# A change to a kernel

A Trainium2 kernel in raw Bass. Each change is traced through the code before it is run; then its result is given, and at the end why.

## The inputs

From the reference program:

~~~python
kernel_name = 'mk_decoder_postln_d2_seqx_r8_f597c8'
~~~

The reference program's inputs, by name, type and shape:

~~~text
x: float32 [32, 128, 128]
ctx_1024: float32 [32, 128, 128]
L0_attn_Wq: float32 [128, 2048]
L0_attn_Wk: float32 [128, 2048]
L0_attn_Wv: float32 [128, 2048]
L0_attn_Wo: float32 [2048, 128]
L0_attn_omega: float32 [16, 32]
L0_attn_mu_raw: float32 [16]
L0_attn_sigma_raw: float32 [16]
L0_attn_eta_raw: float32 [16]
L0_attn_gamma_raw: float32 [16]
L0_attn_tau: float32 [16]
L0_attn_nu_raw: float32 [16]
L0_xattn_igate_w: float32 [8, 384]
L0_xattn_igate_b: float32 [8]
L0_xattn_fgate_w: float32 [8, 384]
L0_xattn_fgate_b: float32 [8]
L0_xattn_ln_scale: float32 [128]
L0_ffn_gate_w: float32 [128, 8]
L0_ffn_gate_b: float32 [8]
L0_ffn_sh_w1: float32 [128, 512]
L0_ffn_sh_b1: float32 [512]
L0_ffn_sh_w2: float32 [512, 128]
L0_ffn_sh_b2: float32 [128]
L0_ffn_ew1: float32 [8, 128, 512]
L0_ffn_eb1: float32 [8, 512]
L0_ffn_ew2: float32 [8, 512, 128]
L0_ffn_eb2: float32 [8, 128]
L1_attn_Wqt: float32 [128, 32]
L1_attn_Wkt: float32 [128, 32]
L1_attn_Wqs: float32 [128, 96]
L1_attn_Wks: float32 [128, 96]
L1_attn_Wv: float32 [128, 128]
L1_attn_Wout: float32 [128, 128]
L1_attn_bout: float32 [128]
L1_attn_w_sigma: float32 [1]
L1_xattn_W: float32 [128, 256]
L1_xattn_b: float32 [128]
L1_ffn_gate_w: float32 [8, 128]
L1_ffn_lb_bias: float32 [8]
L1_ffn_expert_gate_w: float32 [8, 64, 128]
L1_ffn_expert_up_w: float32 [8, 64, 128]
L1_ffn_expert_down_w: float32 [8, 128, 64]
L1_ffn_shared_gate_w: float32 [128, 128]
L1_ffn_shared_up_w: float32 [128, 128]
L1_ffn_shared_down_w: float32 [128, 128]
~~~

## The kernel

This version passes the check below. Parts that the changes do not touch are left out, as marked.

~~~python
import math
from contextlib import ExitStack
import concourse.bass as bass
from concourse import mybir
B, N, D = 32, 128, 128
GB = 4
G = B // GB
W = GB * N
H0, DH0 = 16, 64
H1, DH1 = 8, 16
E0, I0 = 8, 512
CH = I0 // 128
E0S = E0 + 1
H2, DH2 = 16, 8
H2T = H2 // 4
E1, I1 = 8, 64
PAIRS = E1 * I1 // 128
BLK = PAIRS + 1
NEG = -1.0e30
LNS = 6
def decoder(nc, a, out, x5_scratch, x5T_scratch):
    fp32, bf16 = mybir.dt.float32, mybir.dt.bfloat16
    ALU = mybir.AluOpType
    ACT = mybir.ActivationFunctionType
    X = mybir.AxisListType.X
    with ExitStack() as ctx:
        def sb(name, *shape, dtype=fp32):
            return ctx.enter_context(nc.sbuf_tensor(name, list(shape), dtype))
        def sem(name):
            return ctx.enter_context(nc.semaphore(name))
        bank = [ctx.enter_context(nc.psum_tensor(f"bank{i}", [128, W], fp32)) for i in range(8)]
        def prob_T_bank(h):
            return 6 if h < H0 - 2 else h - (H0 - 2)
        def rows(ap, d=D):
            return ap[:, 0:GB * d].rearrange("p (b d) -> p b d", b=GB)
        work = sb("work", 128, 24 * W)
        wk = [work[:, i * W:(i + 1) * W] for i in range(24)]
        streamed = ("x_row", "x_T", "ctx_row", "ctx_T")
        phase2 = ("w_g1", "w_u1", "w_d1", "sel2")
        res = {name: sb("sb_" + name, *a[name].shape) for name in a
               if name not in streamed + phase2 + ("dist", "tramp", "wvT0", "wo0", "sel24")}
# ... lines 42 to 47 left out
        ident, dist, mask_ij, mask_ji, tramp, cols = (res[k] for k in
                                                      ("ident", "dist", "mask_ij", "mask_ji", "tramp", "cols"))
        sgn, top_rows, low_rows, ones_col, half_col = (cols[:, i:i + 1] for i in range(5))
# ... lines 51 to 53 left out
        table_space = sb("table_space", 128, 6 * H0 * N)
        cosT, sinT, dec, dec_inv, wgt, bias_t = (
            table_space[:, i * H0 * N:(i + 1) * H0 * N].rearrange("p (h n) -> p h n", h=H0) for i in range(6))
        x5T_all, x5_all = (table_space[:, i * G * W:(i + 1) * G * W].rearrange("p (g n) -> p g n", g=G)
                           for i in range(2))
        late, at = {}, 2 * G * W
# ... lines 60 to 71 left out
        ang, turns, red = (work[:, i * W:(i + 4) * W].rearrange("p (h n) -> p h n", h=H0) for i in (12, 16, 20))
        x_row, x_T, ctx_T = sb("x_row", 128, GB, D), sb("x_T", 128, W), sb("ctx_T", 128, W)
# ... lines 74 to 79 left out
        nrm = sb("nrm", 128, 2, 8)
        negmax = sb("negmax", 128, 2, GB)
# ... lines 82 to 98 left out
        loaded, loaded_first, tables, par_a, par_v = (sem(n) for n in (
            "loaded", "loaded_first", "tables", "par_a", "par_v"))
        in_x, in_ctx = sem("in_x"), sem("in_ctx")
        chain_v, chain_a = sem("chain_v"), sem("chain_a")
        q_proj, k_proj, v_proj = sem("q_proj"), sem("k_proj"), sem("v_proj")
        q_parts, k_parts, qk_rot = sem("q_parts"), sem("k_parts"), sem("qk_rot")
        squares, norms, norms_sb, diag_done = sem("squares"), sem("norms"), sem("norms_sb"), sem("diag_done")
        v_sb, score, maha, log_done = sem("v_sb"), sem("score"), sem("maha"), sem("log_done")
        logits, exped, prob, prob_T, prob_T_sb = (sem(n) for n in
                                                  ("logits", "exped", "prob", "prob_T", "prob_T_sb"))
# ... lines 109 to 138 left out
            def group_of(name, g):
                return a[name][bass.ds(g, 1)].rearrange("g p n -> (g p) n")
            def load_context(g):
                sp.wait_ge(stored, g * 32 + 16)
                sp.wait_ge(ln_out, g * LNS + 1)
                sp.dma_start(ctx_T[:], group_of("ctx_T", g)).then_inc(in_ctx, 16)
                sp.dma_start(wk[23][:], group_of("ctx_row", g)).then_inc(in_ctx, 16)
# ... lines 146 to 168 left out
        def _(dve):
            v = nc.vector
            count = [0]
            def link(ins):
                count[0] += 1
                ins.then_inc(chain_v, 1)
                dve.wait_ge(chain_v, count[0])
            def restart():
                dve.sem_clear(chain_v)
                count[0] = 0
# ... lines 179 to 208 left out
            PI = 3.1415925
            for h in range(H0):
                last = v.tensor_scalar(ang[:, h], tramp[:], res["freq"][:, h:h + 1], None, ALU.mult)
            link(last)
            dve.wait_ge(par_a, 3)
            link(v.tensor_tensor(bias_t[:], dec[:], dec_inv[:], ALU.mult))
            link(v.tensor_scalar(bias_t[:], bias_t[:], -1.0, 2.0, ALU.mult, ALU.add))
# ... lines 216 to 226 left out
            link(v.tensor_scalar(red, red, PI, -PI, ALU.min, ALU.max))
            v.tensor_scalar(turns, red, math.pi / 2, -2 * math.pi, ALU.is_gt, ALU.mult).then_inc(par_v, 1)
            dve.wait_ge(par_v, 4)
            link(v.scalar_tensor_tensor(turns, red, math.pi / 2, turns, ALU.add, ALU.add))
            v.tensor_scalar(turns, turns, PI, -PI, ALU.min, ALU.max).then_inc(par_v, 1)
            link(v.reciprocal(rnu, nu))
            link(v.tensor_scalar(rnu, rnu, -2.0, None, ALU.mult))
# ... lines 234 to 237 left out
            v.memset(gate[6][:], 1.0)
            dve.wait_ge(par_a, 4)
            for h in range(H0):
                last = v.scalar_tensor_tensor(wgt[:, h], dec[:, h], rnu[:, h:h + 1], wgt[:, h], ALU.mult, ALU.mult)
            link(last)
            mask_b = mask_ij[:].unsqueeze(1).broadcast_to([128, H0, N])
            link(v.scalar_tensor_tensor(bias_t[:], bias_t[:], -0.5 * DH0, mask_b, ALU.mult, ALU.add))
            dve.wait_ge(loaded, 16 * len(rest))
            v.tensor_copy(sel24[:], res["sel24"])
            v.tensor_tensor(res["gate_w"][:, 1], res["gate_w"][:, 1], res["gate_w"][:, 2], ALU.add)
            dve.wait_ge(par_a, 6)
            v.tensor_scalar(sinT[:], sinT[:], sgn, None, ALU.mult).then_inc(tables, 1)
            dve.wait_ge(tables, 1)
            dve.sem_inc(ln_out, 1)
            def norm(g, i, src, dst, stats=ln_stats, rs=ln_rstd, per=LNS, done=None):
                for b in range(GB):
                    last = v.bn_stats(st[:, b, :], src[:, b])
                link(last)
                for b in range(GB):
                    last = v.bn_aggr(mv[:, b, :], st[:, b, :])
                last.then_inc(stats, 1)
                dve.wait_ge(rs, g * per + i + 1)
                for b in range(GB):
                    last = v.tensor_scalar(dst[:, b], src[:, b], mv[:, b, 0:1], rstd[:, b:b + 1],
                                           ALU.subtract, ALU.mult)
                last.then_inc(done, 1)
            def bc(m):
                return m.unsqueeze(2).broadcast_to([128, m.shape[1], 8])
            def top2(p, oh1, oh2, m1, m2, t, r):
                rk = rank.unsqueeze(1).broadcast_to([128, m1.shape[1], 8])
                for oh, m in ((oh1, m1), (oh2, m2)):
                    q = p if oh is oh1 else t
                    link(v.tensor_reduce(m, q, X, ALU.max))
                    link(v.tensor_tensor(oh, q, bc(m), ALU.is_equal))
                    link(v.tensor_tensor(oh, oh, rk, ALU.mult))
                    link(v.tensor_reduce(r, oh, X, ALU.max))
                    link(v.tensor_tensor(oh, rk, bc(r), ALU.is_equal))
                    if oh is oh1:
                        link(v.scalar_tensor_tensor(t, oh, -4.0, p, ALU.mult, ALU.add))
            with dve.Fori(0, G) as g:
                restart()
                bc_h = lambda t, h: t[:, h].unsqueeze(1).broadcast_to([128, GB, N])
                half = ((slice(0, DH0), slice(DH0, 128)), (slice(DH0, 128), slice(0, DH0)))
                for s in range(H0 + 5):
                    h = s - 5
                    if 0 <= h < H0:
                        dve.wait_ge(exped, g * H0 + h + 1)
                        if h >= 2:
                            dve.wait_ge(prob, g * H0 + h - 1)
                        v.reciprocal(rsum[:, h % 2, :], esum[:, h % 4, :]).then_inc(sums_inv, 1)
                    if s < H0:
                        for i, sm, dn in ((0, q_proj, q_parts), (2, k_proj, k_parts)):
                            src = bank[i // 2]
                            if s > 0:
                                dve.wait_ge(qk_rot, g * 2 * H0 + 2 * s - 1 + i // 2)
                            dve.wait_ge(sm, g * H0 + s + 1)
                            v.tensor_tensor(rows(wk[i]), rows(src), bc_h(cosT, s), ALU.mult)
                            for o, p in half:
                                last = v.tensor_tensor(rows(wk[i + 1][o]), rows(src[p]),
                                                       sinT[o, s].unsqueeze(1).broadcast_to([DH0, GB, N]), ALU.mult)
                            last.then_inc(dn, 1)
                    h = s - 2
                    if 0 <= h < H0:
                        M = rows(wk[(11, 21)[h % 2]])
                        dve.wait_ge(norms_sb, g * H0 + h + 1)
                        dve.wait_ge(score, g * H0 + h + 1)
                        for b in range(GB):
                            last = v.scalar_tensor_tensor(M[:, b], dec_inv[:, h], nrm[:, h % 2, 4 + b:5 + b],
                                                          rows(bank[4 + h % 2])[:, b], ALU.mult, ALU.add)
                        link(last)
                        v.scalar_tensor_tensor(M, M, 0.0, bc_h(wgt, h), ALU.min, ALU.mult).then_inc(maha, 1)
                    h = s - 3
                    if 0 <= h < H0:
                        dve.wait_ge(log_done, g * H0 + h + 1)
                        if h > 0:
                            dve.wait_ge(exped, g * H0 + h)
                        link(v.scalar_tensor_tensor(rows(wk[12]), rows(wk[(11, 21)[h % 2]]), coef[:, h:h + 1],
                                                    bc_h(bias_t, h), ALU.mult, ALU.add))
                        v.tensor_reduce(negmax[:, h % 2, :], rows(wk[12]), X, ALU.max,
                                        negate=True).then_inc(logits, 1)
# ... lines 318 to 432 left out
                for s in range(H2):
                    dve.wait_ge(s2, g * H2 + s + 1)
                    S = rows(bank[4 + s % 2])
# ... lines 436 to 515 left out
        def _(act):
            count = [0]
            def link(ins):
                count[0] += 1
                ins.then_inc(chain_a, 1)
                act.wait_ge(chain_a, count[0])
            def restart():
                act.sem_clear(chain_a)
                count[0] = 0
            def fn(o, i, f, **k):
                return nc.scalar.activation(o, i, f, **k)
# ... lines 527 to 529 left out
            link(fn(p_abs[:], p_abs[:], ACT.Exp))
            fn(p_abs[:], p_abs[:], ACT.Ln, bias=1.0).then_inc(par_a, 1)
            fn(p_sig[:], par[:, 80:97], ACT.Exp, scale=-1.0).then_inc(par_a, 1)
            act.wait_ge(par_v, 2)
            link(fn(dec_inv[:], dec[:], ACT.Exp, scale=-1.0))
            fn(dec[:], dec[:], ACT.Exp).then_inc(par_a, 1)
            act.wait_ge(par_v, 3)
            link(fn(bias_t[:], bias_t[:], ACT.Ln))
            fn(wgt[:], bias_t[:], ACT.Exp, scale=-1.0).then_inc(par_a, 1)
            act.wait_ge(par_v, 4)
            fn(sinT[:], red, ACT.Sin).then_inc(par_a, 1)
            act.wait_ge(par_v, 5)
            fn(cosT[:], turns, ACT.Sin).then_inc(par_a, 1)
            act.preload_act_table_set("natural_log_exp_and_others")
            for c in range(4):
                act.wait_ge(fold, c + 1)
                fn(vo[:, 4 * c:4 * c + 4].rearrange("p h d -> p (h d)"), bank[c][:], ACT.Copy).then_inc(fold_sb, 1)
            def norm(g, i, stats=ln_stats, rs=ln_rstd, per=LNS):
                act.wait_ge(stats, g * per + i + 1)
                link(fn(ln_t[:], mv[:, :, 1], ACT.Ln, bias=res["cols"][:, 5:6]))
                fn(rstd[:], ln_t[:], ACT.Exp, scale=-0.5).then_inc(rs, 1)
            def to_T(g, i, src_bank):
                act.wait_ge(act_tr, g * 5 + i + 1)
                fn(act_T[:], src_bank[:], ACT.Copy).then_inc(act_T_sb, 1)
            with act.Fori(0, G) as g:
                restart()
                for s in range(H0 + 7):
                    h = s - 4
                    if 0 <= h < H0:
                        act.wait_ge(logits, g * H0 + h + 1)
                        if h >= 3:
                            act.wait_ge(prob_T, g * H0 + h - 2)
                        P = rows(wk[13 + h % 3])
                        for b in range(GB):
                            last = fn(P[:, b], rows(wk[12])[:, b], ACT.Exp, bias=negmax[:, h % 2, b:b + 1],
                                      accum_out=esum[:, h % 4, b:b + 1])
                        last.then_inc(exped, 1)
                    h = s - 1
                    if 0 <= h < H0:
                        act.wait_ge(qk_rot, g * 2 * H0 + 2 * h + 2)
                        fn(wk[8][:], wk[4 + h % 2][:], ACT.Square)
                        fn(wk[9][:], wk[6 + h % 2][:], ACT.Square).then_inc(squares, 1)
                    h = s - 5
                    if 0 <= h < H0:
                        act.wait_ge(v_proj, g * H0 + h + 1)
                        if h >= 3:
                            act.wait_ge(head_out, g * H0 + h - 2)
                        fn(wk[16 + h % 3][:], bank[2][:], ACT.Copy).then_inc(v_sb, 1)
                    h = s - 6
                    if 0 <= h < H0:
                        act.wait_ge(prob_T, g * H0 + h + 1)
                        if h >= 2:
                            act.wait_ge(head_out, g * H0 + h - 1)
                        fn(wk[19 + h % 2][:], bank[prob_T_bank(h)][:], ACT.Copy).then_inc(prob_T_sb, 1)
                    h = s - 1
                    if 0 <= h < H0:
                        act.wait_ge(norms, g * H0 + h + 1)
                        fn(nrm[:, h % 2, :], bank[3][:, 0:8], ACT.Copy).then_inc(norms_sb, 1)
                    h = s - 2
                    if 0 <= h < H0:
                        act.wait_ge(maha, g * H0 + h + 1)
                        fn(wk[(11, 21)[h % 2]][:], wk[(11, 21)[h % 2]][:], ACT.Ln, bias=1.0).then_inc(log_done, 1)
                norm(g, 0)
                to_T(g, 0, bank[4])
                act.wait_ge(gate_v, g + 1)
                link(fn(gate[1][:], gate[0][:], ACT.Exp))
                fn(gate[1][:], gate[1][:], ACT.Ln, bias=res["cols"][0:8, 6:7]).then_inc(gate_a, 1)
                for h in range(H1):
                    act.wait_ge(arg_done, g * H1 + h + 1)
                    fn(wk[h % 2][:], wk[h % 2][:], ACT.Exp).then_inc(dmat, 1)
                act.wait_ge(gate_T, g + 1)
                fn(eM[:].rearrange("p b h -> p (b h)"), bank[0][:, 0:GB * H1], ACT.Exp, scale=-1.0).then_inc(gate_eM, 1)
                norm(g, 1)
                norm(g, 2)
                to_T(g, 1, bank[6])
                act.wait_ge(rt_v, g + 1)
                fn(rt[4][:], rt[3][:], ACT.Exp).then_inc(rt_a, 1)
                for e in range(E0S):
                    for c in range(CH):
# ... lines 609 to 641 left out
            with act.Fori(0, G) as g:
                restart()
                for p in range(BLK):
                    if p == PAIRS:
                        act.wait_ge(selT_ps, g + 2)
                        fn(selT[:], bank[6][0:8, :], ACT.Copy).then_inc(selT_sb, 1)
                    act.wait_ge(gate_proj, g * BLK + p + 1)
                    if p >= 2:
# ... lines 650 to 654 left out
        def _(pool):
            q = nc.gpsimd
            pool.wait_ge(loaded_first, 16 * len(for_tables))
            pool.wait_ge(loaded, 16 * len(rest))
            with pool.Fori(0, G) as g:
                for name, tile in (("x_T", x_T[:]), ("x_row", x_row[:].rearrange("p b d -> p (b d)"))):
                    q.dma_start(tile, a[name][bass.ds(g, 1)].rearrange("g p n -> (g p) n")).then_inc(in_x, 16)
                for s in range(H0 + 5):
                    if s < H0:
                        pool.wait_ge(q_parts, g * H0 + s + 1)
                        if s >= 2:
                            pool.wait_ge(score, g * H0 + s - 1)
                        q.tensor_tensor(wk[4 + s % 2][:], wk[0][:], wk[1][:], ALU.add).then_inc(qk_rot, 1)
                    h = s - 1
                    if 0 <= h < H0:
                        pool.wait_ge(norms_sb, g * H0 + h + 1)
                        if h >= 2:
                            pool.wait_ge(score, g * H0 + h - 1)
                        q.tensor_tensor(rows(wk[(22, 10)[h % 2]]), ident[:].unsqueeze(1).broadcast_to([128, GB, N]),
                                        nrm[:, h % 2, 0:4].unsqueeze(2).broadcast_to([128, GB, N]),
                                        ALU.mult).then_inc(diag_done, 1)
                    if s < H0:
                        pool.wait_ge(k_parts, g * H0 + s + 1)
                        q.tensor_tensor(wk[6 + s % 2][:], wk[2][:], wk[3][:], ALU.add).then_inc(qk_rot, 1)
                    h = s - 5
                    if 0 <= h < H0:
                        pool.wait_ge(sums_inv, g * H0 + h + 1)
                        P = rows(wk[13 + h % 3])
                        q.tensor_tensor(P, P, rsum[:, h % 2, :].unsqueeze(2).broadcast_to([128, GB, N]),
                                        ALU.mult).then_inc(prob, 1)
                pool.wait_ge(in_ctx, g * 32 + 32)
                for h in range(H1):
                    if h >= 2:
                        pool.wait_ge(qk1, g * H1 + h - 1)
                    q.tensor_tensor(wk[2 + h % 2][:], ctx_T[:], head_mask1[:, h:h + 1].broadcast_to([128, W]),
                                    ALU.mult).then_inc(ctx_masked, 1)
                pool.wait_ge(ln_out, g * LNS + 4)
                q.tensor_tensor(rows(wk[10]), act_row[1][:],
                                res["b_sh"][:].unsqueeze(1).broadcast_to([128, GB, D]), ALU.add).then_inc(xb_done, 1)
                pool.wait_ge(xb_done, g * 2 + 1)
                q.tensor_tensor(rows(wk[10]), rows(wk[10]), act_row[1][:], ALU.add).then_inc(xb_done, 1)
                for h in range(H2):
                    pool.wait_ge(kv2_sb, g * 2 + 1)
                    if h >= 2:
                        pool.wait_ge(s2, g * H2 + h - 1)
                    q.tensor_tensor(wk[2 + h % 2][:], wk[1][:], head_mask2[:, h:h + 1].broadcast_to([128, W]),
                                    ALU.mult).then_inc(k2_masked, 1)
# ... lines 702 to 711 left out
        def _(pe):
            def mm(o, l, r, start=True, stop=True):
                return nc.tensor.matmul(o, l, r, start=start, stop=stop, skip_group_check=True)
            def transposes(dst, src, sem_out):
                for b in range(GB):
                    last = nc.tensor.transpose(rows(dst)[:, b], src[:, b], ident[:])
                last.then_inc(sem_out, 1)
            pe.wait_ge(loaded_first, 16 * len(for_tables))
            pe.wait_ge(loaded, 16 * len(rest))
            for c in range(4):
                for h in range(4 * c, 4 * c + 4):
# ... lines 723 to 725 left out
            with pe.Fori(0, G) as g:
                pe.wait_ge(in_x, g * 32 + 32)
                def scores_of(h, g=g):
                    pe.wait_ge(diag_done, g * H0 + h + 1)
                    if h >= 2:
                        pe.wait_ge(maha, g * H0 + h - 1)
                    S = bank[4 + h % 2]
                    mm(S[:], dec[:, h], wk[(22, 10)[h % 2]][:], stop=False)
                    for b in range(GB):
                        last = mm(rows(S)[:, b], rows(wk[4 + h % 2])[:, b], rows(wk[6 + h % 2])[:, b],
                                  start=False)
                    last.then_inc(score, 1)
                def values_of(h, g=g):
                    if h > 0:
                        pe.wait_ge(v_sb, g * H0 + h)
                    for b in range(GB):
                        last = mm(rows(bank[2])[:, b], rows(x_T)[:, b], vo[:, h], start=b == 0)
                    last.then_inc(v_proj, 1)
                def norms_of(h, g=g):
                    pe.wait_ge(squares, g * H0 + h + 1)
                    if h > 0:
                        pe.wait_ge(norms_sb, g * H0 + h)
                    for b in range(GB):
                        mm(bank[3][:, b:b + 1], rows(wk[9])[:, b], half_col, start=b == 0)
                        last = mm(bank[3][:, 4 + b:5 + b], rows(wk[8])[:, b], half_col, start=False)
                    last.then_inc(norms, 1)
                def transpose_probs(h, g=g):
                    pe.wait_ge(prob, g * H0 + h + 1)
                    if h < H0 - 2 and h > 0:
                        pe.wait_ge(prob_T_sb, g * H0 + h)
                    if h == H0 - 2:
                        pe.wait_ge(k_parts, g * H0 + H0)
                    transposes(bank[prob_T_bank(h)], rows(wk[13 + h % 3]), prob_T)
                def add_head(h, g=g):
                    pe.wait_ge(prob_T_sb, g * H0 + h + 1)
                    pe.wait_ge(v_sb, g * H0 + h + 1)
                    for b in range(GB):
                        last = mm(rows(bank[7])[:, b], rows(wk[19 + h % 2])[:, b], rows(wk[16 + h % 3])[:, b],
                                  start=h == 0 and b == 0, stop=h == H0 - 1)
                    last.then_inc(head_out, 1)
                for s in range(H0 + 7):
                    if s < H0:
                        if s > 0:
                            pe.wait_ge(q_parts, g * H0 + s)
                        mm(bank[0][:], res["wq0"][:, s], x_T[:]).then_inc(q_proj, 1)
                        if s > 0:
                            pe.wait_ge(k_parts, g * H0 + s)
                        mm(bank[1][:], res["wk0"][:, s], x_T[:]).then_inc(k_proj, 1)
                    tail = s >= H0
                    if tail and s - 1 < H0:
                        norms_of(s - 1)
                    if 0 <= s - 2 < H0:
                        scores_of(s - 2)
                    if tail and s - 6 < H0:
                        transpose_probs(s - 6)
                    if 0 <= s - 5 < H0:
                        values_of(s - 5)
                    if 0 <= s - 7:
                        add_head(s - 7)
                    if not tail and 0 <= s - 6:
                        transpose_probs(s - 6)
                    if not tail and 0 <= s - 1:
                        norms_of(s - 1)
# ... lines 789 to 793 left out
                pe.wait_ge(act_T_sb, g * 5 + 1)
                mm(bank[0][0:40, :], gw[:, 0], act_T[:], start=False).then_inc(gates, 1)
                def gate_columns(dst, src, sem_out):
                    for b in range(GB):
                        last = mm(dst[:, b * H1:b * H1 + H1], src[:, b * N:b * N + N], ident[0:8, 0:8], start=b == 0)
                    last.then_inc(sem_out, 1)
# ... lines 800 to 924 left out
            def transpose_choices(k):
                pe.wait_ge(sel_here, k)
                for b in range(GB):
                    last = nc.tensor.transpose(bank[6][0:8, b * N:b * N + N], sel[:, b], ident[:])
                last.then_inc(selT_ps, 1)
# ... lines 930 to 954 left out
def layouts(inp):
# ... lines 956 to 958 left out
    def row_groups(x):
        return c(x.reshape(G, GB, N, D).transpose(0, 2, 1, 3).reshape(G, N, W))
    def T_groups(x):
        return c(x.reshape(G, GB, N, D).transpose(0, 3, 1, 2).reshape(G, D, W))
    def tile(v):
        return c(np.tile(v.reshape(1, -1), (128, 1)))
    def heads(w, parts):
        r = w.reshape(D, 2, H0, DH0)
        return c(np.stack([r[:, p] for p in parts], 2).reshape(D, H0, len(parts) * DH0))
    def spread(i_gate, f_gate, shape):
        r = np.zeros((40,) + shape[1:], i_gate.dtype)
        r[0:8], r[32:40] = i_gate.reshape(shape), f_gate.reshape(shape)
        return r
    i = np.arange(128)
    f32 = np.float32
    cols = np.zeros((128, 40), f32)
    cols[:, 0] = np.where((i < 64) == (i % 64 < 32), -1, 1)
    cols[:, 1], cols[:, 2] = i < H2T * DH2, i >= H2T * DH2
    cols[:, 3], cols[:, 4], cols[:, 5], cols[:, 6] = 1, -0.5, 1e-5, 1
# ... lines 978 to 981 left out
    a = dict(
        x_row=row_groups(f["x"]), x_T=T_groups(f["x"]),
        ctx_row=row_groups(f["ctx_1024"]), ctx_T=T_groups(f["ctx_1024"]),
        ident=np.eye(128, dtype=f32),
# ... lines 986 to 988 left out
        tramp=c(np.tile(i.astype(f32), (128, 1))),
        cols=cols,
# ... lines 991 to 993 left out
        freq=c(np.tile(f["L0_attn_omega"].T, (4, 1))),
        wq0=heads(f["L0_attn_Wq"], (0, 1)), wk0=heads(f["L0_attn_Wk"], (0, 1)),
# ... lines 996 to 1022 left out
def kernel(**inputs):
# ... lines 1024 to 1028 left out
    aps = {k: nc.dram_tensor("in_" + k, v.shape, fp32, kind="ExternalInput").ap() for k, v in arrays.items()}
    out = nc.dram_tensor("out", (B, N, D), fp32, kind="ExternalOutput").ap()
    x5 = nc.dram_tensor("x5_scratch", (G, 128, W), fp32, kind="Internal").ap()
    x5T = nc.dram_tensor("x5T_scratch", (G, 128, W), fp32, kind="Internal").ap()
# ... lines 1033 to 1036 left out
~~~

## The check

Each version is built for the chip and then run in the instruction-level simulator with its race detector on. The run must end, and the outputs must be finite and agree with the reference within bounds. A version can fail by a data race, a semaphore race, a deadlock, NaN or inf, wrong values, a read of memory that it has not written, or a refusal by the build. The simulator fills memory that was never written with NaN and refuses most reads of bytes that still belong to an earlier tile. The race detector takes semaphore waits and drains, with what follows from them, as order. Queue order serves between TensorE's matmuls and transposes, except in the row-tile case below; on another engine it does not order a compute instruction's write after an earlier compute instruction's read, whatever the distance. It also counts as data races, when nothing orders them, two engines on one PSUM bank and 32-partition quadrant, reads included; two matmuls from different row tiles of one tiling mode into one bank and quadrant; and two Pool instructions in which different Q7 cores both read or both write the same 16 partitions, the cores being counted from each operand's start partition. A wait on an engine's compute instruction covers its earlier compute instructions. Most reads of SBUF or PSUM bytes last written under another tensor's name are refused, padding included.

## Change 1, to the kernel above

~~~diff
--- before.py
+++ after.py
@@ -7,6 +7,7 @@
 G = B // GB
 W = GB * N
 H0, DH0 = 16, 64
+HP = H0 // 2
 H1, DH1 = 8, 16
 E0, I0 = 8, 512
 CH = I0 // 128
@@ -28,7 +29,9 @@
             return ctx.enter_context(nc.sbuf_tensor(name, list(shape), dtype))
         def sem(name):
             return ctx.enter_context(nc.semaphore(name))
-        bank = [ctx.enter_context(nc.psum_tensor(f"bank{i}", [128, W], fp32)) for i in range(8)]
+        pair_bank = ctx.enter_context(nc.psum_tensor("pair_bank", [128, 2, W], fp32))
+        bank = ([pair_bank[:, 0], pair_bank[:, 1]]
+                + [ctx.enter_context(nc.psum_tensor(f"bank{i}", [128, W], fp32)) for i in range(2, 8)])
         def prob_T_bank(h):
             return 6 if h < H0 - 2 else h - (H0 - 2)
         def rows(ap, d=D):
@@ -47,13 +50,17 @@
         rest = [name for name in res if name not in for_tables]
         ident, dist, mask_ij, mask_ji, tramp, cols = (res[k] for k in
                                                       ("ident", "dist", "mask_ij", "mask_ji", "tramp", "cols"))
-        sgn, top_rows, low_rows, ones_col, half_col = (cols[:, i:i + 1] for i in range(5))
+        sgn, top_rows, low_rows, ones_col = (cols[:, i:i + 1] for i in range(4))
+        neg_sgn = cols[:, 7:8]
         head_mask1 = cols[:, 8:16]
         head_mask2 = cols[:, 16:32]
         rank = cols[:, 32:40]
-        table_space = sb("table_space", 128, 6 * H0 * N)
-        cosT, sinT, dec, dec_inv, wgt, bias_t = (
-            table_space[:, i * H0 * N:(i + 1) * H0 * N].rearrange("p (h n) -> p h n", h=H0) for i in range(6))
+        table_space = sb("table_space", 128, 4 * H0 * N + 3 * HP * N)
+        dec, dec_inv, wgt, bias_t = (
+            table_space[:, i * H0 * N:(i + 1) * H0 * N].rearrange("p (h n) -> p h n", h=H0) for i in range(4))
+        at = 4 * H0 * N
+        cosT = table_space[:, at:at + HP * N].rearrange("p (h n) -> p h n", h=HP)
+        sin2 = table_space[:, at + HP * N:at + 3 * HP * N].rearrange("p (s h n) -> p s h n", s=2, h=HP)
         x5T_all, x5_all = (table_space[:, i * G * W:(i + 1) * G * W].rearrange("p (g n) -> p g n", g=G)
                            for i in range(2))
         late, at = {}, 2 * G * W
@@ -69,7 +76,18 @@
         p_sig = sb("p_sig", 128, H0 + 1)
         p_col = sb("p_col", 128, 7, H0)
         q_scale = sb("q_scale", 128, 1)
-        ang, turns, red = (work[:, i * W:(i + 4) * W].rearrange("p (h n) -> p h n", h=H0) for i in (12, 16, 20))
+        ang, turns, red = (work[:, i * W:(i + 2) * W].rearrange("p (h n) -> p h n", h=HP) for i in (12, 16, 20))
+        def two(i):
+            return work[:, i * W:(i + 2) * W].rearrange("p (r n) -> p r n", r=2)
+        by_cos, by_sin = two(0), two(2)
+        q_rot, k_rot = [two(4), two(6)], [two(8), two(10)]
+        sq = [two(12), two(14)]
+        M0 = [wk[16 + i] for i in range(4)]
+        diag = [wk[20], wk[21]]
+        norm_row = wk[22][:, 0:2 * N]
+        attn_space = sb("attn_space", 128, 5, W)
+        v_head = [attn_space[:, i] for i in range(3)]
+        prob_head = [attn_space[:, 3 + i] for i in range(2)]
         x_row, x_T, ctx_T = sb("x_row", 128, GB, D), sb("x_T", 128, W), sb("ctx_T", 128, W)
         v1 = sb("v1", 128, GB, H1, DH1 + 1)
         act_row = [sb(f"act_row{i}", 128, GB, D) for i in range(2)]
@@ -77,7 +95,7 @@
         resid = rows(wk[21])
         st, mv = sb("st", 128, GB, 6), sb("mv", 128, GB, 2)
         ln_t, rstd = sb("ln_t", 128, GB), sb("rstd", 128, GB)
-        nrm = sb("nrm", 128, 2, 8)
+        nrm = sb("nrm", 128, 2, 2, 4, 2)
         negmax = sb("negmax", 128, 2, GB)
         esum = sb("esum", 128, 4, GB)
         rsum = sb("rsum", 128, 2, GB)
@@ -100,9 +118,9 @@
             "loaded", "loaded_first", "tables", "par_a", "par_v"))
         in_x, in_ctx = sem("in_x"), sem("in_ctx")
         chain_v, chain_a = sem("chain_v"), sem("chain_a")
-        q_proj, k_proj, v_proj = sem("q_proj"), sem("k_proj"), sem("v_proj")
-        q_parts, k_parts, qk_rot = sem("q_parts"), sem("k_parts"), sem("qk_rot")
-        squares, norms, norms_sb, diag_done = sem("squares"), sem("norms"), sem("norms_sb"), sem("diag_done")
+        proj, v_proj, parts, rot = sem("proj"), sem("v_proj"), sem("parts"), sem("rot")
+        squares, norm_rows, norm_rows_sb, norm_cols, norms_sb, diag_done = (sem(n) for n in (
+            "squares", "norm_rows", "norm_rows_sb", "norm_cols", "norms_sb", "diag_done"))
         v_sb, score, maha, log_done = sem("v_sb"), sem("score"), sem("maha"), sem("log_done")
         logits, exped, prob, prob_T, prob_T_sb = (sem(n) for n in
                                                   ("logits", "exped", "prob", "prob_T", "prob_T_sb"))
@@ -207,7 +225,7 @@
             MAGIC, C1, C2 = 12582912.0, 6.28125, 0.0019350051879882812
             C3 = 2 * math.pi - C1 - C2
             PI = 3.1415925
-            for h in range(H0):
+            for h in range(HP):
                 last = v.tensor_scalar(ang[:, h], tramp[:], res["freq"][:, h:h + 1], None, ALU.mult)
             link(last)
             dve.wait_ge(par_a, 3)
@@ -246,7 +264,8 @@
             v.tensor_copy(sel24[:], res["sel24"])
             v.tensor_tensor(res["gate_w"][:, 1], res["gate_w"][:, 1], res["gate_w"][:, 2], ALU.add)
             dve.wait_ge(par_a, 6)
-            v.tensor_scalar(sinT[:], sinT[:], sgn, None, ALU.mult).then_inc(tables, 1)
+            link(v.tensor_scalar(sin2[:, 0], sin2[:, 1], sgn, None, ALU.mult))
+            v.tensor_scalar(sin2[:, 1], sin2[:, 1], neg_sgn, None, ALU.mult).then_inc(tables, 1)
             dve.wait_ge(tables, 1)
             dve.sem_inc(ln_out, 1)
             def norm(g, i, src, dst, stats=ln_stats, rs=ln_rstd, per=LNS, done=None):
@@ -277,44 +296,46 @@
             with dve.Fori(0, G) as g:
                 restart()
                 bc_h = lambda t, h: t[:, h].unsqueeze(1).broadcast_to([128, GB, N])
-                half = ((slice(0, DH0), slice(DH0, 128)), (slice(DH0, 128), slice(0, DH0)))
-                for s in range(H0 + 5):
-                    h = s - 5
+                for s in range(H0 + 8):
+                    if s < H0:
+                        p = s // 2
+                        dve.wait_ge(proj, g * H0 + s + 1)
+                        if s > 0:
+                            dve.wait_ge(rot, g * H0 + s)
+                        R_I = pair_bank[:].rearrange("p r (b n) -> p (r b) n", b=GB)
+                        v.tensor_tensor(by_cos.rearrange("p r (b n) -> p (r b) n", b=GB), R_I,
+                                        cosT[:, p].unsqueeze(1).broadcast_to([128, 2 * GB, N]), ALU.mult)
+                        v.tensor_tensor(by_sin.rearrange("p r (b n) -> p r b n", b=GB),
+                                        pair_bank[:, ::-1].rearrange("p r (b n) -> p r b n", b=GB),
+                                        sin2[:, :, p].unsqueeze(2).broadcast_to([128, 2, GB, N]),
+                                        ALU.mult).then_inc(parts, 1)
+                    h = s - 6
                     if 0 <= h < H0:
                         dve.wait_ge(exped, g * H0 + h + 1)
                         if h >= 2:
                             dve.wait_ge(prob, g * H0 + h - 1)
                         v.reciprocal(rsum[:, h % 2, :], esum[:, h % 4, :]).then_inc(sums_inv, 1)
-                    if s < H0:
-                        for i, sm, dn in ((0, q_proj, q_parts), (2, k_proj, k_parts)):
-                            src = bank[i // 2]
-                            if s > 0:
-                                dve.wait_ge(qk_rot, g * 2 * H0 + 2 * s - 1 + i // 2)
-                            dve.wait_ge(sm, g * H0 + s + 1)
-                            v.tensor_tensor(rows(wk[i]), rows(src), bc_h(cosT, s), ALU.mult)
-                            for o, p in half:
-                                last = v.tensor_tensor(rows(wk[i + 1][o]), rows(src[p]),
-                                                       sinT[o, s].unsqueeze(1).broadcast_to([DH0, GB, N]), ALU.mult)
-                            last.then_inc(dn, 1)
-                    h = s - 2
+                    h = s - 4
                     if 0 <= h < H0:
-                        M = rows(wk[(11, 21)[h % 2]])
-                        dve.wait_ge(norms_sb, g * H0 + h + 1)
-                        dve.wait_ge(score, g * H0 + h + 1)
-                        for b in range(GB):
-                            last = v.scalar_tensor_tensor(M[:, b], dec_inv[:, h], nrm[:, h % 2, 4 + b:5 + b],
-                                                          rows(bank[4 + h % 2])[:, b], ALU.mult, ALU.add)
+                        p, c = h // 2, h % 2
+                        M = rows(M0[h % 4])
+                        dve.wait_ge(norms_sb, g * HP + p + 1)
+                        dve.wait_ge(score, g * HP + p + 1)
+                        if h >= 4:
+                            dve.wait_ge(prob_T, g * H0 + h - 3)
+                        for b in range(GB):
+                            last = v.scalar_tensor_tensor(M[:, b], dec_inv[:, h], nrm[:, p % 2, c, b // 2, b % 2:b % 2 + 1],
+                                                          rows(bank[4 + c])[:, b], ALU.mult, ALU.add)
                         link(last)
                         v.scalar_tensor_tensor(M, M, 0.0, bc_h(wgt, h), ALU.min, ALU.mult).then_inc(maha, 1)
-                    h = s - 3
+                    h = s - 5
                     if 0 <= h < H0:
+                        M = rows(M0[h % 4])
                         dve.wait_ge(log_done, g * H0 + h + 1)
-                        if h > 0:
-                            dve.wait_ge(exped, g * H0 + h)
-                        link(v.scalar_tensor_tensor(rows(wk[12]), rows(wk[(11, 21)[h % 2]]), coef[:, h:h + 1],
-                                                    bc_h(bias_t, h), ALU.mult, ALU.add))
-                        v.tensor_reduce(negmax[:, h % 2, :], rows(wk[12]), X, ALU.max,
-                                        negate=True).then_inc(logits, 1)
+                        if h >= 2:
+                            dve.wait_ge(exped, g * H0 + h - 1)
+                        link(v.scalar_tensor_tensor(M, M, coef[:, h:h + 1], bc_h(bias_t, h), ALU.mult, ALU.add))
+                        v.tensor_reduce(negmax[:, h % 2, :], M, X, ALU.max, negate=True).then_inc(logits, 1)
                 dve.wait_ge(head_out, g * H0 + H0)
                 link(v.tensor_tensor(resid, rows(bank[7]), x_row[:], ALU.add))
                 dve.wait_ge(in_ctx, g * 32 + 32)
@@ -537,7 +558,7 @@
             link(fn(bias_t[:], bias_t[:], ACT.Ln))
             fn(wgt[:], bias_t[:], ACT.Exp, scale=-1.0).then_inc(par_a, 1)
             act.wait_ge(par_v, 4)
-            fn(sinT[:], red, ACT.Sin).then_inc(par_a, 1)
+            fn(sin2[:, 1], red, ACT.Sin).then_inc(par_a, 1)
             act.wait_ge(par_v, 5)
             fn(cosT[:], turns, ACT.Sin).then_inc(par_a, 1)
             act.preload_act_table_set("natural_log_exp_and_others")
@@ -553,42 +574,44 @@
                 fn(act_T[:], src_bank[:], ACT.Copy).then_inc(act_T_sb, 1)
             with act.Fori(0, G) as g:
                 restart()
-                for s in range(H0 + 7):
-                    h = s - 4
+                for s in range(H0 + 8):
+                    h = s - 6
                     if 0 <= h < H0:
                         act.wait_ge(logits, g * H0 + h + 1)
-                        if h >= 3:
-                            act.wait_ge(prob_T, g * H0 + h - 2)
-                        P = rows(wk[13 + h % 3])
-                        for b in range(GB):
-                            last = fn(P[:, b], rows(wk[12])[:, b], ACT.Exp, bias=negmax[:, h % 2, b:b + 1],
+                        M = rows(M0[h % 4])
+                        for b in range(GB):
+                            last = fn(M[:, b], M[:, b], ACT.Exp, bias=negmax[:, h % 2, b:b + 1],
                                       accum_out=esum[:, h % 4, b:b + 1])
                         last.then_inc(exped, 1)
-                    h = s - 1
-                    if 0 <= h < H0:
-                        act.wait_ge(qk_rot, g * 2 * H0 + 2 * h + 2)
-                        fn(wk[8][:], wk[4 + h % 2][:], ACT.Square)
-                        fn(wk[9][:], wk[6 + h % 2][:], ACT.Square).then_inc(squares, 1)
-                    h = s - 5
+                    if s < H0:
+                        act.wait_ge(parts, g * H0 + s + 1)
+                        if s >= 2:
+                            act.wait_ge(norm_rows, g * HP + s // 2)
+                        fn(sq[s % 2], pair_bank[:], ACT.Square).then_inc(squares, 1)
+                    p = s // 2 - 1
+                    if s % 2 == 0 and 0 <= p < HP:
+                        act.wait_ge(norm_rows, g * HP + p + 1)
+                        fn(norm_row, bank[3][:, 0:2 * N], ACT.Copy).then_inc(norm_rows_sb, 1)
+                    h = s - 7
                     if 0 <= h < H0:
                         act.wait_ge(v_proj, g * H0 + h + 1)
                         if h >= 3:
                             act.wait_ge(head_out, g * H0 + h - 2)
-                        fn(wk[16 + h % 3][:], bank[2][:], ACT.Copy).then_inc(v_sb, 1)
-                    h = s - 6
+                        fn(v_head[h % 3], bank[2][:], ACT.Copy).then_inc(v_sb, 1)
+                    if s % 2 == 0 and 0 <= p < HP:
+                        act.wait_ge(norm_cols, g * HP + p + 1)
+                        fn(nrm[:, p % 2], bank[3][:, 2 * N:4 * N].rearrange("p (i c w) -> p w c i", i=2, c=4)[:, 0:2],
+                           ACT.Copy).then_inc(norms_sb, 1)
+                    h = s - 7
                     if 0 <= h < H0:
                         act.wait_ge(prob_T, g * H0 + h + 1)
                         if h >= 2:
                             act.wait_ge(head_out, g * H0 + h - 1)
-                        fn(wk[19 + h % 2][:], bank[prob_T_bank(h)][:], ACT.Copy).then_inc(prob_T_sb, 1)
-                    h = s - 1
-                    if 0 <= h < H0:
-                        act.wait_ge(norms, g * H0 + h + 1)
-                        fn(nrm[:, h % 2, :], bank[3][:, 0:8], ACT.Copy).then_inc(norms_sb, 1)
-                    h = s - 2
+                        fn(prob_head[h % 2], bank[prob_T_bank(h)][:], ACT.Copy).then_inc(prob_T_sb, 1)
+                    h = s - 4
                     if 0 <= h < H0:
                         act.wait_ge(maha, g * H0 + h + 1)
-                        fn(wk[(11, 21)[h % 2]][:], wk[(11, 21)[h % 2]][:], ACT.Ln, bias=1.0).then_inc(log_done, 1)
+                        fn(M0[h % 4], M0[h % 4], ACT.Ln, bias=1.0).then_inc(log_done, 1)
                 norm(g, 0)
                 to_T(g, 0, bank[4])
                 act.wait_ge(gate_v, g + 1)
@@ -659,29 +682,29 @@
             with pool.Fori(0, G) as g:
                 for name, tile in (("x_T", x_T[:]), ("x_row", x_row[:].rearrange("p b d -> p (b d)"))):
                     q.dma_start(tile, a[name][bass.ds(g, 1)].rearrange("g p n -> (g p) n")).then_inc(in_x, 16)
-                for s in range(H0 + 5):
+                for s in range(H0 + 6):
                     if s < H0:
-                        pool.wait_ge(q_parts, g * H0 + s + 1)
-                        if s >= 2:
-                            pool.wait_ge(score, g * H0 + s - 1)
-                        q.tensor_tensor(wk[4 + s % 2][:], wk[0][:], wk[1][:], ALU.add).then_inc(qk_rot, 1)
-                    h = s - 1
-                    if 0 <= h < H0:
-                        pool.wait_ge(norms_sb, g * H0 + h + 1)
-                        if h >= 2:
-                            pool.wait_ge(score, g * H0 + h - 1)
-                        q.tensor_tensor(rows(wk[(22, 10)[h % 2]]), ident[:].unsqueeze(1).broadcast_to([128, GB, N]),
-                                        nrm[:, h % 2, 0:4].unsqueeze(2).broadcast_to([128, GB, N]),
-                                        ALU.mult).then_inc(diag_done, 1)
-                    if s < H0:
-                        pool.wait_ge(k_parts, g * H0 + s + 1)
-                        q.tensor_tensor(wk[6 + s % 2][:], wk[2][:], wk[3][:], ALU.add).then_inc(qk_rot, 1)
-                    h = s - 5
+                        p = s // 2
+                        pool.wait_ge(parts, g * H0 + s + 1)
+                        if p >= 2:
+                            pool.wait_ge(score, g * HP + p - 1)
+                        q.tensor_tensor((q_rot, k_rot)[s % 2][p % 2], by_cos, by_sin, ALU.add).then_inc(rot, 1)
+                    h = s - 6
                     if 0 <= h < H0:
                         pool.wait_ge(sums_inv, g * H0 + h + 1)
-                        P = rows(wk[13 + h % 3])
+                        P = rows(M0[h % 4])
                         q.tensor_tensor(P, P, rsum[:, h % 2, :].unsqueeze(2).broadcast_to([128, GB, N]),
                                         ALU.mult).then_inc(prob, 1)
+                    p = s // 2 - 1
+                    if s % 2 == 0 and 0 <= p < HP:
+                        pool.wait_ge(norms_sb, g * HP + p + 1)
+                        if p >= 1:
+                            pool.wait_ge(score, g * HP + p)
+                        for c in range(2):
+                            k_norm = nrm[:, p % 2, c, 2:4].rearrange("p c i -> p (c i)")
+                            q.tensor_tensor(rows(diag[c]), ident[:].unsqueeze(1).broadcast_to([128, GB, N]),
+                                            k_norm.unsqueeze(2).broadcast_to([128, GB, N]),
+                                            ALU.mult).then_inc(diag_done, 1)
                 pool.wait_ge(in_ctx, g * 32 + 32)
                 for h in range(H1):
                     if h >= 2:
@@ -725,15 +748,19 @@
             pe.wait_ge(fold_sb, 4)
             with pe.Fori(0, G) as g:
                 pe.wait_ge(in_x, g * 32 + 32)
-                def scores_of(h, g=g):
-                    pe.wait_ge(diag_done, g * H0 + h + 1)
-                    if h >= 2:
-                        pe.wait_ge(maha, g * H0 + h - 1)
-                    S = bank[4 + h % 2]
-                    mm(S[:], dec[:, h], wk[(22, 10)[h % 2]][:], stop=False)
+                def scores_of(p, g=g):
+                    pe.wait_ge(diag_done, g * H0 + 2 * p + 2)
+                    pe.wait_ge(rot, g * H0 + 2 * p + 2)
+                    if p >= 1:
+                        pe.wait_ge(maha, g * H0 + 2 * p)
+                    for c in range(2):
+                        mm(bank[4 + c][:], dec[:, 2 * p + c], diag[c][:], stop=False)
                     for b in range(GB):
-                        last = mm(rows(S)[:, b], rows(wk[4 + h % 2])[:, b], rows(wk[6 + h % 2])[:, b],
-                                  start=False)
+                        for r in range(2):
+                            for c in range(2):
+                                rr = slice(c * DH0, c * DH0 + DH0)
+                                last = mm(rows(bank[4 + c])[:, b], rows(q_rot[p % 2][rr, r])[:, b],
+                                          rows(k_rot[p % 2][rr, r])[:, b], start=False)
                     last.then_inc(score, 1)
                 def values_of(h, g=g):
                     if h > 0:
@@ -741,51 +768,58 @@
                     for b in range(GB):
                         last = mm(rows(bank[2])[:, b], rows(x_T)[:, b], vo[:, h], start=b == 0)
                     last.then_inc(v_proj, 1)
-                def norms_of(h, g=g):
-                    pe.wait_ge(squares, g * H0 + h + 1)
-                    if h > 0:
-                        pe.wait_ge(norms_sb, g * H0 + h)
-                    for b in range(GB):
-                        mm(bank[3][:, b:b + 1], rows(wk[9])[:, b], half_col, start=b == 0)
-                        last = mm(bank[3][:, 4 + b:5 + b], rows(wk[8])[:, b], half_col, start=False)
-                    last.then_inc(norms, 1)
+                def norm_rows_of(p, g=g):
+                    pe.wait_ge(squares, g * H0 + 2 * p + 2)
+                    if p > 0:
+                        pe.wait_ge(norms_sb, g * HP + p)
+                    for r in range(2):
+                        for c in range(4):
+                            last = mm(bank[3][32 * c:32 * c + 32, 0:2 * N], res["norm_sel"][:],
+                                      sq[c // 2][:, r, (c % 2) * 2 * N:(c % 2) * 2 * N + 2 * N], start=r == 0, stop=r == 1)
+                    last.then_inc(norm_rows, 1)
+                def norm_cols_of(p, g=g):
+                    pe.wait_ge(norm_rows_sb, g * HP + p + 1)
+                    for i in range(2):
+                        last = nc.tensor.transpose(bank[3][:, (2 + i) * N:(3 + i) * N], norm_row[:, i * N:i * N + N],
+                                                   ident[:])
+                    last.then_inc(norm_cols, 1)
                 def transpose_probs(h, g=g):
                     pe.wait_ge(prob, g * H0 + h + 1)
                     if h < H0 - 2 and h > 0:
                         pe.wait_ge(prob_T_sb, g * H0 + h)
                     if h == H0 - 2:
-                        pe.wait_ge(k_parts, g * H0 + H0)
-                    transposes(bank[prob_T_bank(h)], rows(wk[13 + h % 3]), prob_T)
+                        pe.wait_ge(parts, g * H0 + H0)
+                        pe.wait_ge(squares, g * H0 + H0)
+                    transposes(bank[prob_T_bank(h)], rows(M0[h % 4]), prob_T)
                 def add_head(h, g=g):
                     pe.wait_ge(prob_T_sb, g * H0 + h + 1)
                     pe.wait_ge(v_sb, g * H0 + h + 1)
                     for b in range(GB):
-                        last = mm(rows(bank[7])[:, b], rows(wk[19 + h % 2])[:, b], rows(wk[16 + h % 3])[:, b],
+                        last = mm(rows(bank[7])[:, b], rows(prob_head[h % 2])[:, b], rows(v_head[h % 3])[:, b],
                                   start=h == 0 and b == 0, stop=h == H0 - 1)
                     last.then_inc(head_out, 1)
-                for s in range(H0 + 7):
+                for s in range(H0 + 8):
                     if s < H0:
                         if s > 0:
-                            pe.wait_ge(q_parts, g * H0 + s)
-                        mm(bank[0][:], res["wq0"][:, s], x_T[:]).then_inc(q_proj, 1)
-                        if s > 0:
-                            pe.wait_ge(k_parts, g * H0 + s)
-                        mm(bank[1][:], res["wk0"][:, s], x_T[:]).then_inc(k_proj, 1)
-                    tail = s >= H0
-                    if tail and s - 1 < H0:
-                        norms_of(s - 1)
-                    if 0 <= s - 2 < H0:
-                        scores_of(s - 2)
-                    if tail and s - 6 < H0:
-                        transpose_probs(s - 6)
-                    if 0 <= s - 5 < H0:
-                        values_of(s - 5)
-                    if 0 <= s - 7:
-                        add_head(s - 7)
-                    if not tail and 0 <= s - 6:
-                        transpose_probs(s - 6)
-                    if not tail and 0 <= s - 1:
-                        norms_of(s - 1)
+                            pe.wait_ge(parts, g * H0 + s)
+                            pe.wait_ge(squares, g * H0 + s)
+                        w = (res["wq0"], res["wk0"])[s % 2][:, s // 2].rearrange("p (r m) -> p r m", r=2)
+                        mm(pair_bank[:, 0], w[:, 0], x_T[:])
+                        mm(pair_bank[:, 1], w[:, 1], x_T[:]).then_inc(proj, 1)
+                    p = (s - 3) // 2
+                    if s % 2 == 1 and 0 <= p < HP:
+                        scores_of(p)
+                    if 0 <= s - 7 < H0:
+                        values_of(s - 7)
+                    if 0 <= s - 8:
+                        add_head(s - 8)
+                    p = s // 2 - 1
+                    if s % 2 == 0 and 0 <= p < HP:
+                        norm_cols_of(p)
+                    if 0 <= s - 7 < H0:
+                        transpose_probs(s - 7)
+                    if s % 2 == 1 and s < H0:
+                        norm_rows_of(s // 2)
                 pe.wait_ge(in_ctx, g * 32 + 32)
                 gw = res["gate_w"]
                 mm(bank[0][0:40, :], gw[:, 1], ctx_T[:], stop=False)
@@ -962,9 +996,8 @@
         return c(x.reshape(G, GB, N, D).transpose(0, 3, 1, 2).reshape(G, D, W))
     def tile(v):
         return c(np.tile(v.reshape(1, -1), (128, 1)))
-    def heads(w, parts):
-        r = w.reshape(D, 2, H0, DH0)
-        return c(np.stack([r[:, p] for p in parts], 2).reshape(D, H0, len(parts) * DH0))
+    def pairs(w):
+        return c(w.reshape(D, 2, HP, 2 * DH0).transpose(0, 2, 1, 3).reshape(D, HP, 4 * DH0))
     def spread(i_gate, f_gate, shape):
         r = np.zeros((40,) + shape[1:], i_gate.dtype)
         r[0:8], r[32:40] = i_gate.reshape(shape), f_gate.reshape(shape)
@@ -972,9 +1005,9 @@
     i = np.arange(128)
     f32 = np.float32
     cols = np.zeros((128, 40), f32)
-    cols[:, 0] = np.where((i < 64) == (i % 64 < 32), -1, 1)
+    cols[:, 0], cols[:, 7] = np.where(i % 64 < 32, -1, 1), np.where(i % 64 < 32, 1, -1)
     cols[:, 1], cols[:, 2] = i < H2T * DH2, i >= H2T * DH2
-    cols[:, 3], cols[:, 4], cols[:, 5], cols[:, 6] = 1, -0.5, 1e-5, 1
+    cols[:, 3], cols[:, 5], cols[:, 6] = 1, 1e-5, 1
     cols[:, 8:16] = (i[:, None] // DH1 == np.arange(H1)) * DH1 ** -0.5
     cols[:, 16:32] = i[:, None] // DH2 == np.arange(H2)
     cols[:, 32:40] = 8 - np.arange(8)
@@ -991,8 +1024,9 @@
         par=tile(np.concatenate([f["L0_attn_" + k] for k in
                                  ("sigma_raw", "eta_raw", "gamma_raw", "nu_raw", "tau", "mu_raw")]
                                 + [f["L1_attn_w_sigma"]])),
-        freq=c(np.tile(f["L0_attn_omega"].T, (4, 1))),
-        wq0=heads(f["L0_attn_Wq"], (0, 1)), wk0=heads(f["L0_attn_Wk"], (0, 1)),
+        norm_sel=c(np.where((np.arange(32) < 2) & (i[:, None] // 64 == np.arange(32)), -0.5, 0).astype(f32)),
+        freq=c(np.tile(f["L0_attn_omega"].reshape(HP, 2, 1, DH0 // 2), (1, 1, 2, 1)).reshape(HP, 128).T),
+        wq0=pairs(f["L0_attn_Wq"]), wk0=pairs(f["L0_attn_Wk"]),
         wvT0=c(f["L0_attn_Wv"].T.reshape(2, H0, DH0, D).transpose(0, 2, 1, 3).reshape(128, H0, D)),
         wo0=c(f["L0_attn_Wo"].reshape(2, H0, DH0, D).transpose(0, 2, 1, 3).reshape(128, H0, D)),
         gate_w=spread(f["L0_xattn_igate_w"], f["L0_xattn_fgate_w"], (H1, 3, D)).transpose(2, 1, 0).copy(),
~~~

### Trace

1. Hunks in order.
- `HP = 8` is new.
- Banks 0 and 1 become `pair_bank` [128, 2, 512].
- `half_col` goes and `neg_sgn = cols[:, 7:8]` comes.
- `table_space` becomes 4·2048 + 3·1024 floats, holding `cosT` [8, 128] and `sin2` [2, 8, 128].
- `ang`, `turns` and `red` shrink to 2 slots each, at 12, 16 and 20.
- Work slots: `by_cos` 0-1, `by_sin` 2-3, `q_rot` 4-7, `k_rot` 8-11, `sq` 12-15, `M0` 16-19, `diag` 20-21, `norm_row` 22. `attn_space` adds 5 slots for `v_head` and `prob_head`.
- `nrm` becomes [128, 2, 2, 4, 2].
- Semaphores become `proj`, `parts`, `rot`, `norm_rows`, `norm_rows_sb`, `norm_cols`.
- The DVE, ACT, Pool and PE attention loops are rewritten per pair.
- The layouts change `cols`, `norm_sel`, `freq`, `wq0` and `wk0`.

2. Space. `table_space` loses 1024 floats (4096 B). `attn_space` adds 10240 B, `norm_sel` 128 B, `nrm` 64 B, so the net is about +6.2 KiB. The total cannot be formed because declarations are left out. The `late` tiles start at float 8192 of 11264, leaving 3072 floats; their sizes are in left-out lines and are not guessed.

3. Are the weights still matched? `pairs` gives (D, 8, 2, 128), so part r has partition c·64+d for head 2p+c. `w[:, 0]` goes to `pair_bank[:, 0]`. `freq` at partition c·64+32t+j is `omega[2p+c, j]`, which fits. The old sign was -1 for part 0 with d<32 and +1 for part 1 with d<32. Now `sin2[:, 0]` uses `sgn` (-1 for d<32) and multiplies part 1 through `pair_bank[:, ::-1]`; `sin2[:, 1]` uses the opposite sign on part 0. These are the same values. The in-place second scaling comes after `link`, so the first one has read `sin2[:, 1]`.

4. Operand legality. `by_sin` uses three free dims (r, b, n). The Trainium skill's vector-operand page describes the tensor_tensor layout as three 3-D patterns, and partitions are counted apart, so it fits. The backward step moves one 2 KiB bank along the partition, not along dim 0. Only one input of each DVE op is in PSUM. The ACT read of 1024 elements over two banks is within its free size. Whether the builder accepts `::-1` is not printed, but nothing forbids it.

5. Norms now come from unrotated projections. Does that change values? Rotation keeps re²+im² at each d, and both parts and 64 partitions are summed by `norm_sel`, -0.5 on columns 0 and 1. Partition 32c+j of bank 3 holds head j, with c = 0,1 for q batches 0-1 and 2-3, and c = 2,3 for k. The columns are (b%2)·128+n. Each 32-partition quadrant has its own `start=r == 0`, so clearing stays inside its quadrant. Columns 2..31 of `norm_sel` are zero, so all 128 partitions of `norm_row` are written. After the transposes, column i·128+32c+w is copied to `nrm[w, c, i]`. DVE reads `[c, b//2, b%2]` (q) and Pool reads `[c, 2:4]` (k), agreeing with the old 4..7 and 0..3.

6. Scores. Bank 4+c gets the full-height `dec`/`diag` matmul with start, then eight K=64 matmuls, always from rows c·64. Do two different row tiles of one mode meet in one bank? No: rows 0-63 go only to bank 4 and rows 64-127 only to bank 5. The increment is on the last c=1 matmul, while bank 4 was finished by another row tile. The skill's TensorE page says matmuls complete in program order and that one increment on the last tile is sound. The full-height matmul shares rows with each tile that follows it.

7. First trips, g=0.
- PE s=0 projects q; s=1 waits parts 1 and squares 1, projects k, and `norm_rows_of(0)` waits squares 2.
- s=2: ACT waits parts 3 and norm_rows 1, squares, copies `norm_row`. PE `norm_cols_of(0)` follows, ACT writes `nrm`, and Pool makes diag 1 and 2 after rot 3.
- s=3: PE scores(0) waits diag_done 2 and rot 2.
- s=4: DVE maha for head 0 waits score 1.
- s=5: PE scores(1) waits maha 2, from DVE s=5, which needs proj 6; PE issued that proj earlier in s=5. No cycle.

8. Middle trip.
- s=7: PE scores(2) waits maha 4. DVE at s=7 first waits exped 2, which ACT gives from logits 2 (DVE s=6), before ACT reaches its `v_proj` wait. Then values(0), transposes of head 0 (prob 1 from Pool s=6) and norm_rows(3) follow.
- s=8: DVE head 4 waits prob_T 1, given in PE s=7. PE norm_cols(3) waits norm_rows_sb 4, which ACT gives before its `v_proj` 2 wait.

9. Last trips. norm_cols(7) is at s=16, scores(7) at s=17, DVE maha of head 15 at s=19, logits at s=20, exp and prob at s=21, transposes and values at s=22, `add_head(15)` at s=23. Ranges of 24 cover PE, ACT and DVE; Pool's 22 reaches head 15 at s=21.

10. Ring reuse.
- `sq[s%2]` waits norm_rows s//2, the pair before.
- `q_rot[p%2]` waits score p-1, pair p-2.
- `diag` waits score p.
- `M0[h%4]` waits prob_T h-3, head h-4; Pool's in-place write precedes that transpose.
- `negmax` waits exped h-1, head h-2.
- `nrm[p%2]` has no direct wait on DVE readers. ACT waits norm_cols p+1, and PE issues that after scores(p-1), which waited maha 2p-2, so heads through 2p-3 are finished. This closes.
- `by_cos` and `by_sin` wait rot s.

11. PSUM collisions. ACT squares wait `parts`, after both DVE reads; PE waits both `parts` and `squares` before rewriting. At head 14, transposes into bank 0 wait parts 16 and squares 16. Bank 3 alternates through norm_rows, norm_rows_sb, norm_cols, norms_sb.

12. Removed waits. The `wk[12]` wait on exped went with that buffer. The ACT wait on prob_T before exp went because exp is in place and the DVE wait carries it. Pool's later write of `wk[2]` follows sums_inv 16, which depends through score 8 on rot 16, so its own reads of `by_sin` are done. `resid` in slot 21 waits head_out 16, after PE read `diag[1]`.

13. Group boundary and set-up. PE waits fold_sb 4 before proj, so first DVE writes to slots 0-3 follow the fold. DVE waits par_a 6 before slots 16 and up are reused. `norm_sel` is in `res`, and PE waits both load counts. At the next group, ACT's `sq` write follows `parts`, which covers earlier DVE work. The store and the later wk users are in left-out lines.

14. Forecast. No printed line breaks. The riskiest new access is `nrm[:, p % 2]` being rewritten while DVE reads the pair two back; `pe.wait_ge(maha, g * H0 + 2 * p)` closes it through `norm_cols`. Residual risk is SBUF and `late` space and the reversed slice. A pass is expected.

Verdict before the run: it passes the check (chance of passing: 82 in 100).

### Result

The version passed the check. It also gave the right result on a Trainium2 chip.

## Why change 1 passed

A near version failed with a data race:

~~~text
PsumBankConflict: PSUM bank conflict (core 0): DVE READ(pair_bank) and the earlier Activation READ(pair_bank) both use PSUM bank 0, partitions 0-31, and nothing orders them: the earlier instruction is Activation instruction #14 and engine DVE is only synchronized with Activation instructions through #13.
Prior Instruction I-1332 : ACT Activation wait:S[proj]>=R[Activation_tmp_1329] out=[dt.float32@work_set+6144:[[12288, 128], [1, 1024]]] in=[dt.float32@pair_bank_set:[[1024, 128], [1, 1024]], 0, 1, 0] func=ActivationFunctionType.Square  update:S[squares]++1
[cut]
~~~

From that version to this one:

~~~diff
--- before.py
+++ after.py
@@ -585,5 +585,5 @@
                         last.then_inc(exped, 1)
                     if s < H0:
-                        act.wait_ge(proj, g * H0 + s + 1)
+                        act.wait_ge(parts, g * H0 + s + 1)
                         if s >= 2:
                             act.wait_ge(norm_rows, g * HP + s // 2)
@@ -772,5 +772,5 @@
                     pe.wait_ge(squares, g * H0 + 2 * p + 2)
                     if p > 0:
-                        pe.wait_ge(norm_rows_sb, g * HP + p)
+                        pe.wait_ge(norms_sb, g * HP + p)
                     for r in range(2):
                         for c in range(4):
@@ -780,6 +780,4 @@
                 def norm_cols_of(p, g=g):
                     pe.wait_ge(norm_rows_sb, g * HP + p + 1)
-                    if p > 0:
-                        pe.wait_ge(norms_sb, g * HP + p)
                     for i in range(2):
                         last = nc.tensor.transpose(bank[3][:, (2 + i) * N:(3 + i) * N], norm_row[:, i * N:i * N + N],
~~~

The easiest place to break is `pair_bank`, which DVE and ACT both read in every trip with `s < H0`. DVE reads it for `by_cos` and again for `by_sin`, and only the second instruction increments `parts`. ACT then squares `pair_bank[:]` behind `act.wait_ge(parts, g * H0 + s + 1)`, so both DVE reads are finished. PE overwrites the banks only after `parts` and `squares`.

The near version had ACT wait on `proj`, the same event that releases DVE. Its message names I-1332, an ACT Square with `wait:S[proj]`, writing `work_set+6144` (slot 12, `sq[0]`). It conflicts with a DVE read of bank 0, partitions 0-31. The rule is in the check's text, the message and the PSUM skill page: two engines on one bank and 32-partition quadrant need an order, reads included. The skill page reports wrong data from colliding ScalarE and VectorE reads on trn2.

The second hunk only moves a wait on bank 3. PE's next norm rows must follow ACT's copy into `nrm`, and in both versions they do: `norm_rows_of(p)` also waits for squares 2p + 2, from ACT's square in trip 2p + 1, which comes after the copy in trip 2p. The first hunk is the repair. With `norms_sb` awaited there, the wait dropped from `norm_cols_of` is redundant: `norm_cols_of(p)` also waits for `norm_rows_sb`, which follows those rows.

The trace in hindsight. The forecast was right. Step 11 decided it: "ACT squares wait `parts`, after both DVE reads", and bank 3 alternates through its four semaphores. Step 14 ranked the reuse of `nrm` as the riskiest access, and that reasoning holds: `norm_cols_of(p)` follows `scores_of(p - 1)`, whose maha wait of 2p - 2 covers heads through 2p - 3.

The pass settles three open doubts: whether the builder takes `pair_bank[:, ::-1]` (step 4), whether SBUF and the `late` tiles fit (step 2; net growth recounts to 6304 bytes, `freq` being 32 bytes smaller), and the left-out later users of the work slots (step 13). Steps 2 and 13 rested partly on left-out lines and said so.

To carry over. When a change lets a second engine read a PSUM bank and 32-partition quadrant that another engine already reads, check that one reader is ordered after the other's completion, not merely after the producer, and that the next writer is ordered after both.
